# A change to a kernel

A Trainium2 kernel in raw Bass. Each change is traced through the code before it is run; then its result is given, and at the end why.

## The inputs

From the reference program:

~~~python
kernel_name = 'mk_flamingo_gated_d1_seqx_r2_8a8de3'
~~~

The reference program's inputs, by name, type and shape:

~~~text
x: float32 [8, 224, 2048]
ctx_1024: float32 [8, 750, 512]
mask_SxS2_ff0: float32 [224, 750]
g_xattn: float32 [1]
g_ffn: float32 [1]
L0_ffn_Wq: float32 [64, 2048]
L0_ffn_Wr: float32 [48, 64]
L0_ffn_aux_keys: float32 [512, 64]
L0_ffn_aux_values: float32 [512, 2048]
L0_ffn_Wvd: float32 [128, 2048]
L0_ffn_Wvu: float32 [2048, 128]
L0_ffn_Wu1: float32 [512, 2048]
L0_ffn_bu1: float32 [512]
L0_ffn_Wu2: float32 [1, 512]
L0_ffn_bu2: float32 [1]
L0_ffn_gate_w1: float32 []
L0_ffn_gate_bias: float32 []
L0_ffn_log_rel: float32 [512]
~~~

## The kernel

This version passes the check below. Parts that the changes do not touch are left out, as marked.

~~~python
from contextlib import ExitStack
import concourse.bass as bass
from concourse import mybir
ALU = mybir.AluOpType
ACT = mybir.ActivationFunctionType
AX = mybir.AxisListType
F32 = mybir.dt.float32
BF16 = mybir.dt.bfloat16
BATCH, SEQ, HID = 8, 224, 2048
CTX, CDIM = 750, 512
HEADS, KV = 32, 8
REP = HEADS // KV
D = HID // HEADS
GW = REP * D
TOP = 128
REST = SEQ - TOP
QUAD = TOP // REP
NB = REST // QUAD
NCH = 6
CW = 768
LAST = CTX - 5 * 128
MAIN = 512
MID = CTX - MAIN
GROUPS = BATCH * KV
PAIRS = GROUPS // 2
UNITS = REP + NB
NU = GROUPS * UNITS
EPS = 1e-5
BOT, RDIM, NSLOT, TOPK, VB, F1 = 64, 48, 512, 8, 128, HID // 4
KC = HID // 128
# ... lines 31 to 34 left out
STAGE_SLOTS = 3
LATE_STATS = {1: (4, 5), 2: (6, 7), 3: (8, 9), 4: (10, 11), 5: (12, 13)}
EARLY = 3
EARLY_AT = GROUPS - 1 - 4 * EARLY
LOG_STEP = 6
WVU_PIECES = range(4, 8)
FINISH = {8: (0, 1), 9: (2, 3), 10: (4, 5), 11: (6, 7), 12: (8, 9), 13: (10,), 14: (11, 12, 13)}
GATES = (range(0, 7), range(7, 9), range(9, 10), range(10, 11), range(11, 12), range(12, 13))
# ... lines 43 to 57 stand in the diff
        def sb(name, shape, dt=F32):
            return ctx.enter_context(nc.sbuf_tensor(name, shape, dt))
        def pb(name, shape):
            return ctx.enter_context(nc.psum_tensor(name, shape, F32))
        def sem(name):
            return ctx.enter_context(nc.semaphore(name))
# ... lines 64 to 68 left out
        gathered = sb("gathered", [QUAD, NB, REP, 6])
# ... lines 70 to 80 left out
        ln_scale = sb("ln_scale", [128, 1 + NB])
        ln_bias = sb("ln_bias", [128, 1 + NB])
# ... lines 83 to 115 left out
        def carve(phase, shape, dt=F32):
            words = 1
            for n in shape[1:]:
                words *= n
            words = words * (2 if dt == BF16 else 4) // 4
            at = used[phase]
            used[phase] = at + words
            assert used[phase] <= (KEEP if phase == "keep" else KEEP + SHARED), (phase, used[phase])
            ap = arena[0:shape[0], at:at + words]
            ap = ap.bitcast(BF16) if dt == BF16 else ap
            if len(shape) == 3:
                ap = ap.rearrange("p (a b) -> p a b", a=shape[1])
            elif len(shape) == 4:
                ap = ap.rearrange("p (a b c) -> p a b c", a=shape[1], b=shape[2])
            elif len(shape) == 5:
                ap = ap.rearrange("p (a b c d) -> p a b c d", a=shape[1], b=shape[2], c=shape[3])
            return ap
        xa = carve("keep", [128, BATCH, HID])
        w1_raw = carve("keep", [128, KC, F1])
        w1_lo = carve("keep", [128, KC, F1], BF16)
        wq_cat = carve("keep", [128, KC, 2 * BOT], BF16)
        keys_raw = carve("keep", [128, NSLOT])
        rk_aug = carve("keep", [128, NSLOT])
        wq_at = used["keep"]
        wq_raw = carve("keep", [128, KC, BOT])
# ... lines 141 to 143 left out
        mask_sb = carve("attention", [128, 1 + NB, CTX])
        s_sb = carve("attention", [128, RING, CW])
        p_sb = carve("attention", [128, RING, CW])
        p_lo = carve("attention", [128, RING, CW], BF16)
# ... lines 148 to 158 stand in the diff
        h_lo = carve("ffn", [128, 4, 4, 128], BF16)
        stage_at = used["ffn"] + 3 * HID
        x2b = carve("ffn", [128, B_TILES, HID])
        slots = arena[:, stage_at:stage_at + STAGE_SLOTS * (2 * NSLOT + 2 * VB)].rearrange("p (s n) -> p s n", s=STAGE_SLOTS)
        av_stage = slots[:, :, 0:2 * NSLOT].rearrange("p s (k n) -> p s k n", k=2)
        wvd_stage = slots[:, :, 2 * NSLOT:2 * NSLOT + 2 * VB].rearrange("p s (k n) -> p s k n", k=2)
        v2 = carve("ffn", [128, 4, VB])
        b1_rows = carve("ffn", [128, F1])
        w2_rows = carve("ffn", [128, F1])
        w_rows = carve("ffn", [128, NSLOT])
        w_t = carve("ffn", [128, 4, 128])
        z_cat = carve("ffn", [128, TILES, 2, 128], BF16)
        carve("ffn", [128, 264])
        q_aug = carve("ffn", [128, 128])
        q_cat = carve("ffn", [128, 128], BF16)
        rel_rows = carve("ffn", [128, NSLOT])
        q_tmp = carve("ffn", [128, BOT])
        q_rows = carve("ffn", [128, BOT])
        g_rows = carve("ffn", [128, F1])
        wvu = carve("ffn", [128, HID])
        psum = pb("psum", [128, 8, 512])
        flat_ps = psum[:, :, :].rearrange("p b n -> p (b n)")
# ... lines 181 to 190 stand in the diff
            return range(0, 4) if n % 2 == 0 else range(2, NCH)
        def mid_chunks(n):
            return range(4, NCH) if n % 2 == 0 else range(0, 2)
        consts_set = sem("consts_set")
# ... lines 195 to 220 left out
        rest_normed = sem("rest_normed")
        rest_first = sem("rest_first")
        top_second = sem("top_second")
# ... lines 224 to 236 stand in the diff
        turned = sem("turned")
        evac_a = sem("evac_a")
        evac_v = sem("evac_v")
# ... lines 240 to 312 left out
        def place(k):
            window, m = divmod(k, UNITS)
            return window, m
# ... lines 316 to 329 stand in the diff
            else:
                eng.wait_ge(evac_a, evacs_before(n + 1, False))
        def rows_of(t):
            return xa[:, t, :] if t < BATCH else x2b[:, t - BATCH, :]
# ... lines 334 to 341 left out
        TAIL = FINISH[TILES]
        TAIL_SEQ = (7, 0, 1, 3, 4, 5, 2, 7, 0, 1, 3, 4)
        TAIL_BANKS = {(u, n): TAIL_SEQ[4 * i + n] for i, u in enumerate(TAIL) for n in range(4)}
        def tail_user(u, n):
            at = 4 * TAIL.index(u) + n
            users = [k for k in range(at) if TAIL_SEQ[k] == TAIL_SEQ[at]]
# ... lines 348 to 350 left out
        FIRST = -2 * UNITS
        TO_CLOSE = 2
        @block.sync
        def _(sp):
            def load_rest(b):
                sp.dma_start(xb[:, b % 3], x_rest[b]).then_inc(rest_loaded[b % 3], 16)
            def load_top(b):
                sp.dma_start(xa[:, b, :], x_top[b]).then_inc(top_loaded[b], 16)
            def load_k(g):
                for part in range(2):
                    sp.dma_start(k_raw[D * part:D * part + D, g % 2, :], k_t[g]).then_inc(k_loaded[g % 2], 16)
# ... lines 362 to 371 left out
            def spill_rest(b):
                sp.wait_ge(x_added, KV * (b + 1))
                for r in range(REP):
                    for j in range(NB):
                        at = b * REST + j * QUAD
                        sp.dma_start(spill[at:at + QUAD].rearrange("i (g r d) -> i g r d", g=KV, r=REP)[:, :, r, :],
                                     xb[QUAD * r:QUAD * r + QUAD, b % 3, j].rearrange("i (g d) -> i g d", g=KV)).then_inc(spilled[b % 3], 16)
# ... lines 379 to 391 left out
            for dst, src in ((wr_t[:, :], wr), (wr_rows[:, :], wr_rows_in), (scal, scalars), (keys_raw[0:BOT, :], keys_t), (keys_raw[BOT:128, :], keys_t)):
                sp.dma_start(dst[:], src).then_inc(small_loaded, 16)
            sp.wait_ge(pads_set, 1)
            sp.dma_start(rk_aug[BOT:BOT + 1, :], log_rel).then_inc(rel_loaded, 16)
            for window in range(GROUPS):
                b, g = window // KV, window % KV
                if window + 2 < GROUPS:
                    sp.wait_ge(v_split, window + 1)
                    load_v(window + 2)
                    sp.wait_ge(scored, UNITS * (window + 1))
# ... lines 402 to 410 left out
                if g == 2 and b + 2 < BATCH:
                    if b >= 1:
                        sp.wait_ge(spilled[(b + 2) % 3], 16 * REP * NB * ((b - 1) // 3 + 1))
                    load_rest(b + 2)
            def load_piece(i):
                slot = i % STAGE_SLOTS
                sp.dma_start(av_stage[:, slot], av_t[i]).then_inc(v2_loaded[slot], 16)
                sp.dma_start(wvd_stage[:, slot], wvd_t[i]).then_inc(v2_loaded[slot], 16)
            for b in (BATCH - 2, BATCH - 3):
                sp.wait_ge(spilled[b % 3], 16 * REP * NB * (b // 3 + 1))
            sp.dma_start(wvu, wvu_t).then_inc(wvu_loaded, 16)
            sp.wait_ge(scored, NU)
# ... lines 423 to 428 left out
            sp.wait_ge(spilled[(BATCH - 1) % 3], 16 * REP * NB * ((BATCH - 1) // 3 + 1))
# ... lines 430 to 445 left out
        def _(pool):
# ... lines 447 to 459 left out
            for q in range(REP):
                pool.wait_ge(quad_set, q + 1)
                pool.affine_select(out=quad[:, :].rearrange("p (r i) -> p r i", r=REP), in_=quad[:, :].rearrange("p (r i) -> p r i", r=REP),
                                   compare_op=ALU.not_equal, fill=1.0 / REP, base=-QUAD * q, pattern=[[0, REP], [-1, QUAD]],
                                   channel_multiplier=1).then_inc(quad_set, 1)
            def root(i, cols):
# ... lines 466 to 469 left out
                else:
                    pool.wait_ge(rest_spread, 16 * REP * (i - 1))
                    pool.wait_ge(top_merged, i)
                pool.tensor_scalar(ln_ve[:, cols], ln_mv[:, cols, 1], EPS, float(D), ALU.add, ALU.mult).then_inc(ln_ve_done, 1)
            def factors(i, cols):
# ... lines 475 to 480 left out
                if i >= 3:
                    pool.wait_ge(rest_normed, NB * (i - 2))
                pool.tensor_tensor(ln_scale[:, cols], ln_ve[:, cols], ln_half[:, cols], ALU.pow).then_inc(ln_scale_done, 1)
                pool.wait_ge(ln_scale_done, 2 * i + 1)
# ... lines 485 to 496 stand in the diff
                ins.then_inc(small_step, 1)
                pool.wait_ge(small_step, steps[0])
            def root2(first, last):
                cols = slice(first, last)
                pool.wait_ge(mv2_done, last)
                small(pool.tensor_tensor(ga[:, cols], mv_all[:, cols, 1], eps_col[:, cols], ALU.add))
                pool.tensor_tensor(rstd_all[:, cols], ga[:, cols], half_col[:, cols], ALU.pow).then_inc(rstd2_done, last - first)
            whole = slice(0, 1 + NB)
# ... lines 505 to 518 stand in the diff
                if 0 <= n < NU:
# ... lines 520 to 528 stand in the diff
                    pool.tensor_tensor(v_lo[:, g % 2], v_raw[:, g % 2], v_hi[:, g % 2, :, 0:D],
                                       ALU.subtract).then_inc(v_split, 1)
                if m == 2 and window == -1:
                    pool.tensor_scalar(xn_top[:, 1, :], xa[:, 0, 2 * GW:4 * GW], ln_scale[:, 0:1], ln_bias[:, 0:1],
                                       ALU.mult, ALU.add).then_inc(top_second, 1)
                if m == 0 and window >= 0 and window % KV == 3 and window // KV + 1 < BATCH:
                    root(window // KV + 2, whole)
                if m == 1 and window >= 0 and window % KV == 3 and window // KV + 1 < BATCH:
                    factors(window // KV + 2, whole)
                if m == 0 and 4 <= window < 4 + KC:
                    i = window - 4
                    pool.wait_ge(w1_loaded[i // 4], 16)
                    pool.tensor_tensor(w1_lo[:, i, :], w1_raw[:, i, :], high(w1_raw[:, i, :]), ALU.subtract).then_inc(w1_split, 1)
                if window == GROUPS - 2 and m == 4:
                    root2(0, EARLY)
                if m == 0 and 20 <= window < 22:
                    i = window - 20
                    pool.wait_ge(wq_hi_done, 1)
                    pool.tensor_tensor(wq_cat[:, 8 * i:8 * i + 8, BOT:2 * BOT], wq_raw[:, 8 * i:8 * i + 8, :], wq_cat[:, 8 * i:8 * i + 8, 0:BOT],
                                       ALU.subtract).then_inc(wq_split, 1)
            pool.wait_ge(keys_hi_done, 1)
            pool.wait_ge(rk_summed, 1)
            pool.tensor_scalar(keys_raw, keys_raw, float(BOT) ** -0.5, None, ALU.mult).then_inc(keys_split, 1)
            pool.wait_ge(keys_split, 1)
            pool.tensor_tensor(keys_lo[:, :], keys_raw, keys_hi[:, :], ALU.subtract).then_inc(keys_split, 1)
            for t in range(EARLY, TILES):
                root2(t, t + 1)
                if t in WVU_PIECES:
                    n = t - WVU_PIECES[0]
                    cols = slice(512 * n, 512 * n + 512)
# ... lines 559 to 561 left out
                    pool.tensor_tensor(wvu_lo[:, cols], wvu[:, cols], high(wvu[:, cols]), ALU.subtract).then_inc(wvu_split, 1)
            pool.wait_ge(rstd2_done, TILES)
            small(pool.tensor_tensor(ga[:, :], rstd_all[:, :], rstd_all[:, :], ALU.mult))
            pool.tensor_tensor(log_var[:, :], ga[:, :], mv_all[:, :, 1], ALU.mult).then_inc(log_in_done, 1)
# ... lines 566 to 570 left out
            pool.tensor_tensor(base_bias[:, :], gb[:, :], minus_one[:, :], ALU.mult).then_inc(base_ready, 1)
# ... lines 572 to 581 left out
            for tiles in GATES:
                cols = slice(tiles[0], tiles[-1] + 1)
# ... lines 584 to 589 left out
                small(pool.tensor_scalar(ga[:, cols], gb[:, cols], scal_neg[:, 1:2], scal_neg[:, 2:3], ALU.mult, ALU.add))
                sigmoid(cols)
                small(pool.tensor_scalar(gb[:, cols], ga[:, cols], EARLY_EXIT, None, ALU.is_ge))
                small(pool.tensor_tensor(aux_scale[:, cols], ga[:, cols], gb[:, cols], ALU.mult))
                pool.wait_ge(weighed, tiles[-1] + 1)
                small(pool.tensor_tensor(gb[:, cols], wsum_all[:, cols], minus_one[:, cols], ALU.pow))
                small(pool.tensor_tensor(ga[:, cols], gb[:, cols], aux_scale[:, cols], ALU.mult))
                pool.tensor_scalar(aux_scale[:, cols], ga[:, cols], tanh_gf[:, 0:1], None, ALU.mult).then_inc(gate_ready, len(tiles))
# ... lines 598 to 601 left out
            pool.tensor_scalar(last_col[:, 7:8], ga[:, u:u + 1], tanh_gf[:, 0:1], None, ALU.mult).then_inc(factor_ready, 1)
        @block.scalar
        def _(act):
# ... lines 605 to 607 left out
            def norm_top(pair):
                b, at = pair // 4, pair % 4 * 2 * GW
                act.wait_ge(ln_done, b + 2 if b else 1)
                act.activation(xn_top[:, pair % 2, :], xa[:, b, at:at + 2 * GW], ACT.Identity, bias=ln_bias[:, 0:1],
# ... lines 612 to 634 stand in the diff
                if 0 <= n < NU and not evac_on_dve(n):
                    act.wait_ge(turned, n + 1)
                    act.activation(p_sb[:, n % RING, :], flat_ps[:, turned_at(n):turned_at(n) + CW], ACT.Copy).then_inc(evac_a, 1)
                n = k + 4
                if 0 <= n < NU:
                    act.wait_ge(maxed, n + 1)
                    act.activation(s_sb[:, n % RING, 0:CTX], s_sb[:, n % RING, 0:CTX], ACT.Exp, bias=neg_max[:, n % 4, :],
                                   scale=-1.0).then_inc(exped, 1)
                g = window + 1
                if m == 0 and 0 <= g < GROUPS:
                    act.wait_ge(v_loaded[g % 2], 16 * (g // 2 + 1))
                    if g >= 2:
                        act.wait_ge(valued, UNITS * (g - 1))
                    else:
                        act.wait_ge(v_ones_set, 1)
                    act.activation(v_hi[:, g % 2, :, 0:D], v_raw[:, g % 2], ACT.Copy).then_inc(v_hi_done, 1)
                pair = window // 2 + 1
# ... lines 652 to 658 stand in the diff
                        norm_top(4 * (window // KV) + 1 + window % KV)
                    elif later < BATCH and window % KV == 3:
                        norm_top(4 * later)
                    elif later < BATCH and window % KV in (4, 5, 6):
# ... lines 663 to 665 left out
                if window == 2 and m == 2:
                    act.wait_ge(small_loaded, 80)
                    act.activation(tanh_gf[:, :], scal[:, 0:1], ACT.Tanh).then_inc(gf_tanh, 1)
                    act.activation(keys_hi[:, :], keys_raw, ACT.Copy, scale=float(BOT) ** -0.5).then_inc(keys_hi_done, 1)
                if window == 3 and m == 2:
                    act.wait_ge(weights_loaded, 16)
                    act.activation(wq_cat[:, :, 0:BOT], wq_raw, ACT.Copy).then_inc(wq_hi_done, 1)
                if k in (NU - 4, NU - 3):
                    round_h(0, k - (NU - 4))
            def base(u):
                act.wait_ge(base_ready, 1)
                act.activation(rows_of(u), rows_of(u), ACT.Identity, bias=base_bias[:, u:u + 1],
                               scale=base_scale[:, u:u + 1]).then_inc(base_done, 1)
            def query_lo(t):
# ... lines 680 to 682 left out
                act.activation(q_tmp, psum[:, 3, BOT:2 * BOT], ACT.Copy).then_inc(q_half, 1)
# ... lines 684 to 686 left out
            def query_hi(t):
# ... lines 688 to 690 left out
                act.activation(q_cat[0:BOT, :], q_aug[0:BOT, :], ACT.Copy).then_inc(q_cat_hi, 1)
# ... lines 692 to 694 left out
            def weigh(t):
                act.wait_ge(selected, t + 1)
                act.activation(w_rows, w_rows, ACT.Exp, bias=neg_top[:, :], scale=-1.0, accum_out=wsum_all[:, t:t + 1]).then_inc(weighed, 1)
            def copy_w(t):
                act.wait_ge(w_turned, t + 1)
                act.activation(w_t, psum[:, 6, :].rearrange("p (m n) -> p m n", m=4), ACT.Copy).then_inc(w_t_ready, 1)
            def round_z(t):
                act.wait_ge(z_summed, t + 1)
                act.activation(z_cat[:, t, 0, :], psum[:, 6, 0:128], ACT.Copy).then_inc(z_ready, 1)
# ... lines 704 to 706 left out
            act.wait_ge(spilled[(BATCH - 3) % 3], 16 * REP * NB * ((BATCH - 3) // 3 + 1))
            act.activation(g_rows[0:RDIM, :], psum[0:RDIM, 5, :], ACT.Copy, scale=float(RDIM) ** -0.5).then_inc(rk_ready, 1)
            round_h(1, 0)
            act.wait_ge(route_summed, 1)
            act.activation(rk_aug[0:BOT, :], psum[0:BOT, 4, :], ACT.Copy).then_inc(tables_ready, 1)
# ... lines 712 to 715 left out
            for t in range(1, TILES):
                if t + 1 <= TILES:
                    round_h(t, 3)
                if t == 1:
                    act.wait_ge(v2_piece, KC // 2)
                    act.activation(v2, psum[:, 6, :].rearrange("p (m n) -> p m n", m=4), ACT.Copy).then_inc(v2_ready, 1)
# ... lines 722 to 726 left out
                if t == LOG_STEP:
                    act.wait_ge(log_in_done, 1)
                    act.activation(log_var[:, :], log_var[:, :], ACT.Ln, bias=1.0).then_inc(log_var_done, 1)
# ... lines 730 to 737 left out
                if t == 1:
                    act.wait_ge(spilled[(BATCH - 1) % 3], 16 * REP * NB * ((BATCH - 1) // 3 + 1))
# ... lines 740 to 748 left out
            act.activation(last_col[:, 0:1], learned[:, TILES - 1:TILES], ACT.Exp, bias=scal_neg[:, 3:4], scale=-1.0).then_inc(last_exped, 1)
            round_z(TILES - 1)
            act.wait_ge(last_clipped, 1)
            act.activation(last_col[:, 4:5], last_col[:, 3:4], ACT.Exp, bias=scal_neg[:, 2:3], scale=scal_neg[:, 1:2]).then_inc(last_exped, 1)
# ... lines 753 to 757 left out
        def _(pe):
            pe.wait_ge(ident_ready, 1)
            def turn_first(i):
                pe.wait_ge(top_normed, 1)
# ... lines 762 to 768 stand in the diff
                if pair == 1:
                    pe.wait_ge(top_second, 1)
                else:
                    pe.wait_ge(top_normed, pair)
                if pair >= 4:
# ... lines 774 to 780 stand in the diff
            def turn_rows(pair, turns, bank):
                at = pair % 4 * 2 * D
                for i, turn in enumerate(turns):
                    if turn < 2:
                        src = xn_top[:, pair % 2, turn * 128:turn * 128 + 128]
                    elif turn < 2 + NB:
                        src = xn_rest[:, turn - 2, at:at + 2 * D]
                    else:
# ... lines 789 to 826 stand in the diff
                    pe.wait_ge(pads_zero, 1)
                if n >= 2:
                    evac_wait(pe, n - 2)
                for c in main_chunks(n):
                    at = turned_at(n) + c * 128
                    pe.transpose(flat_ps[:, at:at + 128], s_sb[:, n % RING, c * 128:(c + 1) * 128], ident[:, :])
            def turn_mid(n):
                if n >= 1:
                    evac_wait(pe, n - 1)
                for c in mid_chunks(n):
                    at = turned_at(n) + c * 128
                    mm = pe.transpose(flat_ps[:, at:at + 128], s_sb[:, n % RING, c * 128:(c + 1) * 128], ident[:, :])
                mm.then_inc(turned, 1)
            def value(n):
                g, m = n // UNITS, n % UNITS
                u = g % 2
                if m == 0:
# ... lines 844 to 850 stand in the diff
                for c in range(NCH):
                    rows = chunk_rows(c)
                    hi = high(p_sb[0:rows, n % RING, c * 128:(c + 1) * 128])
                    pe.matmul(o, hi, v_hi[0:rows, u, c, :], start=(c == 0), stop=False, skip_group_check=True)
                    pe.matmul(o[:, 0:D], hi, v_lo[0:rows, u, c, :], start=False, stop=False, skip_group_check=True)
                pe.wait_ge(p_split, n + 1)
                for c in range(NCH):
                    rows = chunk_rows(c)
                    lo = p_lo[0:rows, n % RING, c * 128:(c + 1) * 128]
                    mm = pe.matmul(o, lo, v_hi[0:rows, u, c, :], start=False, stop=(c == NCH - 1), skip_group_check=True)
                mm.then_inc(valued, 1)
            def turn_h(t, j):
                pe.wait_ge(h_staged, 4 * t + j + 1)
                if t == 0 and j == 0:
                    pe.wait_ge(maxed, NU)
                if t >= 1 or j >= 2:
                    pe.wait_ge(h_split, 4 * t + j - 1)
                for k in range(4):
                    mm = pe.transpose(psum[:, j % 2, k * 128:(k + 1) * 128], h_rows[:, j % 2, k * 128:(k + 1) * 128], ident[:, :])
                mm.then_inc(h_turned, 1)
            def sum_wide(t, j, halves=range(2)):
# ... lines 872 to 877 left out
                for kk in range(2 * halves[0], 2 * halves[-1] + 2):
                    k = 4 * j + kk
                    for n, (h, w) in enumerate(((h_hi, high(w1_raw[:, k, :])), (h_hi, w1_lo[:, k, :]), (h_lo, high(w1_raw[:, k, :])))):
                        mm = pe.matmul(psum[:, 2, :], h[:, j, kk, :], w, start=(k == 0 and n == 0), stop=(k == KC - 1 and n == 2))
                if 1 in halves:
                    mm.then_inc(w1_quarter, 1)
            def sum_query(t, j):
                pe.wait_ge(h_split, 4 * t + j + 1)
                if t == 0 and j == 0:
                    pe.wait_ge(wq_split, 2)
                    pe.wait_ge(evac_a, evacs_before(NU, False))
                if j == 0 and t >= 1:
                    pe.wait_ge(q_ready, t)
                for kk in range(4):
                    k = 4 * j + kk
                    pe.matmul(psum[:, 3, 0:2 * BOT], h_hi[:, j, kk, :], wq_cat[:, k, :], start=(k == 0), stop=False, skip_group_check=True)
                    mm = pe.matmul(psum[:, 3, 0:BOT], h_lo[:, j, kk, :], wq_cat[:, k, 0:BOT], start=False, stop=(k == KC - 1),
                                   skip_group_check=True)
                mm.then_inc(query_quarter, 1)
            turn_first(0)
            pe.wait_ge(quad_set, 1 + REP)
            pe.wait_ge(own_merged, 1)
# ... lines 900 to 919 stand in the diff
                    turn_q(window)
                if k in (-3, -2):
                    turn_first(k + 4)
            def sum_v2(pieces):
                for i in pieces:
                    pe.wait_ge(v2_loaded[i % STAGE_SLOTS], 32 * (1 + i // STAGE_SLOTS))
                    for kk in range(2):
                        for m in range(4):
                            mm = pe.matmul(psum[:, 6, m * 128:(m + 1) * 128], av_stage[:, i % STAGE_SLOTS, kk, m * 128:(m + 1) * 128],
                                           wvd_stage[:, i % STAGE_SLOTS, kk, :], start=(i == 0 and kk == 0 and m == 0),
                                           stop=(i == KC // 2 - 1 and kk == 1), skip_group_check=True)
                    mm.then_inc(v2_piece, 1)
            def aux_part(t, i):
                part = finish_part(t, i)
                if part is None:
                    return
                u, n = part
# ... lines 937 to 941 left out
                bank = TAIL_BANKS.get((u, n), 7)
# ... lines 943 to 955 left out
                cols = slice(512 * n, 512 * n + 512)
                for first, (z, w) in enumerate(((0, high(wvu[:, cols])), (0, wvu_lo[:, cols]), (1, high(wvu[:, cols])))):
                    mm = pe.matmul(aux_ps(u, n), z_cat[:, u, z, :], w, start=(first == 0), stop=(first == 2))
                mm.then_inc(aux_summed, 1)
            def turn_w(t):
# ... lines 961 to 965 left out
                for m in range(4):
                    mm = pe.transpose(psum[:, 6, m * 128:(m + 1) * 128], w_rows[:, m * 128:(m + 1) * 128], ident[:, :])
                mm.then_inc(w_turned, 1)
            def sum_z(t):
                pe.wait_ge(w_t_ready, t + 1)
                for m in range(4):
                    mm = pe.matmul(psum[:, 6, 0:128], v2[:, m, :], w_t[:, m, :], start=(m == 0), stop=(m == 3))
                mm.then_inc(z_summed, 1)
# ... lines 974 to 999 left out
            pe.wait_ge(x_added, GROUPS)
# ... lines 1001 to 1056 left out
        def _(dve):
            dve.memset(s_sb[:, :, CTX:CW], 0.0).then_inc(pads_zero, 1)
            dve.memset(v_hi[:, :, :, :], 1.0).then_inc(v_ones_set, 1)
            dve.memset(rk_aug[:, :], 0.0).then_inc(pads_set, 1)
            def top_stats(b, c):
                if c == 0:
                    dve.wait_ge(top_loaded[b], 16)
                ins = dve.bn_stats(stats_top[:, c, :], xa[:, b, 512 * c:512 * c + 512])
                if c == 3:
                    ins.then_inc(top_summed, 1)
            def rest_stats(b, j):
                if j == 0:
                    dve.wait_ge(rest_loaded[b % 3], 16 * (b // 3 + 1))
                ins = dve.bn_stats(stats_rest[:, j, :], xb[:, b % 3, j, :])
# ... lines 1071 to 1073 left out
                dve.wait_ge(top_summed, b + 1)
                dve.bn_aggr(ln_mv[:, 0, :], stats_top[:, :, :]).then_inc(top_merged, 1)
            def merge_rest(b):
                dve.wait_ge(rest_gathered, 16 * REP * b)
# ... lines 1078 to 1095 stand in the diff
            for j in range(NB):
                rest_stats(0, j)
            dve.wait_ge(rest_summed, 1)
# ... lines 1099 to 1105 stand in the diff
            dve.tensor_tensor(own_sq[:, :], own_dev[:, :], own_dev[:, :], ALU.mult).then_inc(own_step, 1)
            dve.wait_ge(own_step, 2)
            dve.tensor_tensor(own_sum[:, :], own_sq[:, :], own_mv[:, :, 1], ALU.add).then_inc(own_step, 1)
            dve.tensor_copy(ln_mv[:, 1:1 + NB, 0], psum[:, 5, 0:NB])
# ... lines 1110 to 1113 left out
            def add_part(g, units):
                b, slot = g // KV, g % KV
                o = mix_ps[:, g % 2, 0:UNITS * (D + 1)].rearrange("p (m e) -> p m e", m=UNITS)
                if units[0] == 0:
                    dve.wait_ge(valued, UNITS * (g + 1))
                    inverse = mix_ps[:, g % 2, 512 - UNITS:512]
                    dve.reciprocal(inverse, o[:, :, D]).then_inc(den_done, 1)
                    dve.wait_ge(den_done, 2 * g + 1)
                    dve.tensor_scalar(r_den[:, :], inverse, tanh_gx[:, 0:1], None, ALU.mult).then_inc(den_done, 1)
# ... lines 1123 to 1129 stand in the diff
                if units[-1] == UNITS - 1:
                    ins.then_inc(x_added, 1)
            def stats_of(t):
                if t >= BATCH:
# ... lines 1134 to 1146 left out
            def stage_h(t, j):
                rows = rows_of(t)
# ... lines 1149 to 1152 left out
                dve.tensor_scalar(h_rows[:, j % 2, :], rows[:, 512 * j:512 * j + 512], mv_all[:, t, 0:1], rstd_all[:, t:t + 1],
                                  ALU.subtract, ALU.mult).then_inc(h_staged, 1)
            def next_stats(window, m):
# ... lines 1156 to 1160 left out
                b, at = divmod(window + 5, KV)
                b += 1
                if m == 2 and window >= 3 and b < BATCH and at < NB:
                    rest_stats(b, at)
                elif m == 2 and window >= 3 and b < BATCH and at < NB + 4:
                    top_stats(b, at - NB)
            def split_h(t, j):
                dve.wait_ge(h_hi_done, 4 * t + j + 1)
                dve.tensor_tensor(h_lo[:, j], psum[:, j % 2, :].rearrange("p (k n) -> p k n", k=4), h_hi[:, j],
                                  ALU.subtract).then_inc(h_split, 1)
            for k in range(FIRST, NU + TO_CLOSE):
                window, m = place(k)
                n = k + 4
                if n == REP:
# ... lines 1175 to 1180 stand in the diff
                n = k + 2
                if 0 <= n < NU and evac_on_dve(n):
                    dve.wait_ge(turned, n + 1)
                    dve.tensor_copy(p_sb[:, n % RING, :], flat_ps[:, turned_at(n):turned_at(n) + CW]).then_inc(evac_v, 1)
                if m == 0 and window >= 1:
                    add_part(window - 1, range(0, 3))
                if m == 1 and window >= 1:
                    add_part(window - 1, range(3, UNITS))
                pair = window // 2 + 1
# ... lines 1190 to 1203 stand in the diff
                    if window % KV == 2 and m == 2:
                        merge_top(b)
                        merge_rest(b)
                if m == 2 and EARLY_AT <= window < EARLY_AT + 4 * EARLY:
                    u, c = divmod(window - EARLY_AT, 4)
# ... lines 1209 to 1215 left out
                if k == NU - 5:
                    stage_h(0, 0)
                    stage_h(0, 1)
                if k in (NU - 3, NU - 2):
                    split_h(0, k - (NU - 3))
                    stage_h(0, k - (NU - 3) + 2)
            dve.wait_ge(x_added, GROUPS)
            for b in range(BATCH - 3, BATCH - 1):
                dve.wait_ge(spilled[b % 3], 16 * REP * NB * (b // 3 + 1))
# ... lines 1225 to 1227 left out
            def dot(t):
                dve.wait_ge(gelu_done, t + 1)
                dve.tensor_tensor_reduce(g_rows, g_rows, w2_rows, 1.0, 0.0, ALU.mult, ALU.add, learned[:, t:t + 1]).then_inc(dotted, 1)
            def select(t, between=None):
# ... lines 1232 to 1245 left out
                dve.scalar_tensor_tensor(w_rows, w_rows, -1.0e30, rel_rows, ALU.mult, ALU.add).then_inc(logits_done, 1)
                dve.wait_ge(logits_done, t + 1)
                dve.tensor_tensor_reduce(w_rows, psum[:, 5, :], w_rows, -1.0, 3.4e38, ALU.add, ALU.min, neg_top[:, :]).then_inc(selected, 1)
            def preact(t):
# ... lines 1250 to 1254 left out
                dve.tensor_tensor(g_rows, psum[:, 2, :], b1_rows, ALU.add).then_inc(preact_done, 1)
            def join_query(t):
# ... lines 1257 to 1259 left out
                dve.tensor_tensor(q_rows, psum[:, 3, 0:BOT], q_tmp, ALU.add).then_inc(q_joined, 1)
# ... lines 1261 to 1265 left out
            def split_query(t):
                dve.wait_ge(q_cat_hi, t + 1)
                dve.tensor_tensor(q_cat[BOT:128, :], q_aug[0:BOT, :], q_cat[0:BOT, :], ALU.subtract).then_inc(q_cat_done, 1)
            def finish(t, i):
                part = finish_part(t, i)
# ... lines 1271 to 1278 left out
                rows = rows_of(u)[:, 512 * n:512 * n + 512]
                dve.scalar_tensor_tensor(rows, aux_ps(u, n), aux_scale[:, u:u + 1], rows, ALU.mult, ALU.add).then_inc(y_added, 1)
            def split_z(t):
                dve.wait_ge(z_ready, t + 1)
                dve.tensor_tensor(z_cat[:, t, 1, :], psum[:, 6, 0:128], z_cat[:, t, 0, :], ALU.subtract).then_inc(z_split, 1)
# ... lines 1284 to 1308 left out
            for t in range(1, TILES):
# ... lines 1310 to 1332 left out
                if t == LOG_STEP:
                    dve.wait_ge(log_var_done, 1)
                    dve.tensor_reduce(log_sum[:, :], log_var[:, :], AX.X, ALU.add).then_inc(log_summed, 1)
# ... lines 1336 to 1348 left out
                if t == LOG_STEP:
                    dve.wait_ge(mean_summed, 1)
                    dve.tensor_scalar(log_mean[:, :], psum[:, 7, 0:1], 1.0 / ROWS, 1e-6, ALU.mult, ALU.add).then_inc(mean_scaled, 1)
# ... lines 1352 to 1354 left out
            done = [0]
            def last(ins):
                done[0] += 1
                ins.then_inc(last_step, 1)
                dve.wait_ge(last_step, done[0])
# ... lines 1360 to 1384 left out
def kernel(**inputs):
# ... lines 1386 to 1391 left out
    c, xs, mk = a["ctx_1024"], a["x"], a["mask_SxS2_ff0"]
# ... lines 1393 to 1431 left out
~~~

## The check

Each version is built for the chip and then run in the instruction-level simulator with its race detector on. The run must end, and the outputs must be finite and agree with the reference within bounds. A version can fail by a data race, a semaphore race, a deadlock, NaN or inf, wrong values, a read of memory that it has not written, or a refusal by the build. The simulator fills memory that was never written with NaN and refuses most reads of bytes that still belong to an earlier tile.

## Change 1, to the kernel above

~~~diff
--- before.py
+++ after.py
@@ -43,15 +43,16 @@
 ONE_EXP_CAP = 80.0
 EULER = 2.718281828459045
 RING = 3
+DVE_EVACS = (1, 7)
 def high(ap):
     return ap.bitcast(BF16)[..., 1::2]
 def chunk_rows(c):
     return LAST if c == NCH - 1 else 128
 def evac_on_dve(n):
-    return False
+    return n % (2 * UNITS) in DVE_EVACS
 def evacs_before(n, on_dve):
-    whole, part = divmod(n, UNITS)
-    return sum(whole + (1 if m < part else 0) for m in range(UNITS) if evac_on_dve(m) == on_dve)
+    whole, part = divmod(n, 2 * UNITS)
+    return sum(whole + (1 if m < part else 0) for m in range(2 * UNITS) if evac_on_dve(m) == on_dve)
 def flamingo_block(nc, x_top, x_rest, k_t, v_rows, mask, g_x, av_t, wvd_t, w1_t, wq_t, wr, wr_rows_in, keys_t, log_rel, rel, b1, w2, wvu_t,
                    scalars, spill, out):
     with ExitStack() as ctx:
@@ -148,11 +149,11 @@
         xn_top = carve("attention", [128, 2, 2 * GW])
         xn_rest = carve("attention", [128, NB, KV * D])
         k_raw = carve("attention", [128, 2, CTX])
-        k_lo = carve("attention", [128, 2, CTX], BF16)
+        carve("attention", [128, CTX])
         v_raw = carve("attention", [128, 2, NCH, D])
         v_hi = carve("attention", [128, 2, NCH, D + 1], BF16)
         v_lo = carve("attention", [128, 2, NCH, D], BF16)
-        q_t = carve("attention", [128, 2, 2, UNITS, 128], BF16)
+        q_t = carve("attention", [128, 2, UNITS, 128])
         xb = carve("attention", [128, 3, NB, KV * D])
         h_rows = carve("ffn", [128, 2, 512])
         h_hi = carve("ffn", [128, 4, 4, 128], BF16)
@@ -181,10 +182,7 @@
         mix_ps = psum[:, 6:8, :]
         def score_at(n):
             return 0 if n % 2 == 0 else 2 * 512 - MID
-        def score_cols(n, main):
-            if n % 2 == 0:
-                return slice(0, MAIN) if main else slice(MAIN, CTX)
-            return slice(MID, CTX) if main else slice(0, MID)
+        SCORE_STEPS = ((slice(512, 750), slice(238, 476)), (slice(0, 274), slice(476, 750)), (slice(274, 512), slice(0, 238)))
         def turned_at(n):
             return 3 * 512 + n % 2 * CW
         def main_chunks(n):
@@ -224,13 +222,12 @@
         spilled = [sem(f"spilled{i}") for i in range(3)]
         k_loaded = [sem("k_loaded0"), sem("k_loaded1")]
         v_loaded = [sem("v_loaded0"), sem("v_loaded1")]
-        k_split = sem("k_split")
         v_hi_done = sem("v_hi_done")
         v_split = sem("v_split")
         q_turned = sem("q_turned")
-        q_hi_done = sem("q_hi_done")
-        q_hi_own = sem("q_hi_own")
-        q_split = sem("q_split")
+        q_first = sem("q_first")
+        q_copied = sem("q_copied")
+        middle_written = sem("middle_written")
         scored = sem("scored")
         maxed = sem("maxed")
         exped = sem("exped")
@@ -316,14 +313,14 @@
         def turned_slot(n):
             u, m = n // UNITS % 2, n % UNITS
             if m < REP:
-                return m % 2, (0 if u == 0 else 5) + m // 2
-            return u, 2 + (m - REP)
+                return (0 if u == 0 else 5) + m // 2
+            return 2 + (m - REP)
+        def crossed(cols):
+            return cols.rearrange("p (q a d) -> p q a d", a=2, d=D)
         def turn_range(window):
             return range(0, 4) if window % 2 == 0 else range(4, 7)
         FIRST_TURNS = (range(0, 2), range(2, 5), range(5, 7))
         FIRST_BANK = (1, 0, 1)
-        def queries_before(pair):
-            return 4 * pair + 2 if pair else 0
         def evac_wait(eng, n):
             if evac_on_dve(n):
                 eng.wait_ge(evac_v, evacs_before(n + 1, True))
@@ -485,12 +482,6 @@
                 pool.tensor_tensor(ln_neg[:, cols], ln_mv[:, cols, 0], ln_scale[:, cols], ALU.mult).then_inc(ln_scale_done, 1)
                 pool.wait_ge(ln_scale_done, 2 * i + 2)
                 pool.tensor_tensor(ln_bias[:, cols], ln_neg[:, cols], ln_minus[:, cols], ALU.mult).then_inc(ln_done, 1)
-            def split_k(g):
-                pool.wait_ge(k_loaded[g % 2], 32 * (g // 2 + 1))
-                if g >= 2:
-                    pool.wait_ge(scored, UNITS * (g - 1))
-                pool.tensor_tensor(k_lo[:, g % 2, :], k_raw[:, g % 2, :], high(k_raw[:, g % 2, :]),
-                                   ALU.subtract).then_inc(k_split, 1)
             steps = [0]
             def small(ins):
                 steps[0] += 1
@@ -505,14 +496,18 @@
             top_col, rest_cols = slice(0, 1), slice(1, 1 + NB)
             root(0, top_col)
             factors(0, top_col)
-            split_k(0)
             root(1, rest_cols)
             factors(1, rest_cols)
             pool.wait_ge(ln_done, 2)
             for cols, done in ((slice(0, 2 * D), rest_first), (slice(2 * D, KV * D), rest_widened)):
                 for j in range(NB):
-                    pool.tensor_scalar(xn_rest[:, j, cols], xb[:, 0, j, cols], ln_scale[:, 1 + j:2 + j], ln_bias[:, 1 + j:2 + j],
-                                       ALU.mult, ALU.add).then_inc(done, 1)
+                    scale, bias = ln_scale[:, 1 + j:2 + j], ln_bias[:, 1 + j:2 + j]
+                    if j == 1:
+                        dst, src = crossed(xn_rest[:, j, cols]), crossed(xb[:, 0, j, cols])
+                        pool.tensor_scalar(dst[:, :, 1, :], src[:, :, 0, :], scale, bias, ALU.mult, ALU.add)
+                        pool.tensor_scalar(dst[:, :, 0, :], src[:, :, 1, :], scale, bias, ALU.mult, ALU.add).then_inc(done, 1)
+                    else:
+                        pool.tensor_scalar(xn_rest[:, j, cols], xb[:, 0, j, cols], scale, bias, ALU.mult, ALU.add).then_inc(done, 1)
             for k in range(FIRST, NU):
                 window, m = place(k)
                 n = k + 2
@@ -520,9 +515,6 @@
                     evac_wait(pool, n)
                     pool.tensor_tensor(p_lo[:, n % RING, :], p_sb[:, n % RING, :], high(p_sb[:, n % RING, :]),
                                        ALU.subtract).then_inc(p_split, 1)
-                g = window + 2
-                if m == 5 and 1 <= g < GROUPS:
-                    split_k(g)
                 g = window + 1
                 if m == 2 and 0 <= g < GROUPS:
                     pool.wait_ge(v_hi_done, g + 1)
@@ -612,23 +604,25 @@
                                scale=ln_scale[:, 0:1]).then_inc(top_normed, 1)
             def norm_rest(b, j):
                 act.wait_ge(ln_done, b + 2)
-                act.activation(xn_rest[:, j, :], xb[:, b % 3, j, :], ACT.Identity, bias=ln_bias[:, 1 + j:2 + j],
-                               scale=ln_scale[:, 1 + j:2 + j]).then_inc(rest_normed, 1)
+                scale, bias = ln_scale[:, 1 + j:2 + j], ln_bias[:, 1 + j:2 + j]
+                if j == 1:
+                    dst, src = crossed(xn_rest[:, j, :]), crossed(xb[:, b % 3, j, :])
+                    act.activation(dst[:, :, 1, :], src[:, :, 0, :], ACT.Identity, bias=bias, scale=scale)
+                    act.activation(dst[:, :, 0, :], src[:, :, 1, :], ACT.Identity, bias=bias, scale=scale).then_inc(rest_normed, 1)
+                else:
+                    act.activation(xn_rest[:, j, :], xb[:, b % 3, j, :], ACT.Identity, bias=bias, scale=scale).then_inc(rest_normed, 1)
             def round_h(t, j):
                 act.wait_ge(h_turned, 4 * t + j + 1)
                 if t >= 1:
                     act.wait_ge(w1_quarter, 4 * (t - 1) + j + 1)
                 act.activation(h_hi[:, j], psum[:, j % 2, :].rearrange("p (k n) -> p k n", k=4), ACT.Copy).then_inc(h_hi_done, 1)
-            def round_q(bank, pair, half, turns, count):
-                act.wait_ge(q_turned, count)
-                act.activation(q_t[D * half:D * half + D, pair % 2, half, turns[0]:turns[-1] + 1, :],
-                               mix_ps[D * half:D * half + D, bank, 0:128 * len(turns)].rearrange("p (t n) -> p t n", n=128),
-                               ACT.Copy).then_inc(q_hi_done, 1)
-            def round_first(i):
-                for half in range(2):
-                    round_q(FIRST_BANK[i], 0, half, FIRST_TURNS[i], i + 1)
+            def copy_first(i):
+                turns = FIRST_TURNS[i]
+                act.wait_ge(q_turned, i + 1)
+                act.activation(q_t[:, 0, turns[0]:turns[-1] + 1, :],
+                               mix_ps[:, FIRST_BANK[i], 0:128 * len(turns)].rearrange("p (t n) -> p t n", n=128), ACT.Copy).then_inc(q_first, 1)
             norm_top(0)
-            round_first(0)
+            copy_first(0)
             for k in range(FIRST, NU):
                 window, m = place(k)
                 n = k + 2
@@ -652,7 +646,7 @@
                 if m == 4 and 1 <= pair < PAIRS:
                     act.wait_ge(q_turned, window + 4)
                 if k in (-3, -2):
-                    round_first(k + 4)
+                    copy_first(k + 4)
                 later = (window - 3) // KV + 1
                 if m == 6 and window >= 1:
                     if window % KV in (1, 2):
@@ -762,7 +756,7 @@
                 if i == 1:
                     pe.wait_ge(rest_first, NB)
                 if i == 2:
-                    pe.wait_ge(q_split, 2)
+                    pe.wait_ge(q_first, 1)
                 turn_rows(0, FIRST_TURNS[i], FIRST_BANK[i])
             def turn_q(window):
                 pair = window // 2 + 1
@@ -774,7 +768,7 @@
                     pe.wait_ge(rest_normed, NB * (pair // 4 - 1) + (2 if pair % 4 == 0 and window % 2 == 0 else NB))
                 if window == 0:
                     pe.wait_ge(rest_widened, NB)
-                    pe.wait_ge(q_split, 6)
+                    pe.wait_ge(q_first, 3)
                 if window >= 1:
                     pe.wait_ge(x_added, window)
                 turn_rows(pair, turn_range(window), (window + 1) % 2)
@@ -789,38 +783,30 @@
                         src = xn_top[:, pair % 2, GW + (turn - 5) * 128:GW + (turn - 5) * 128 + 128]
                     mm = pe.transpose(mix_ps[:, bank, i * 128:(i + 1) * 128], src, ident[:, :])
                 mm.then_inc(q_turned, 1)
-            def score_main(n):
-                g, m = n // UNITS, n % UNITS
-                pair = g // 2
-                half, turn = turned_slot(n)
-                if m == 0:
-                    pe.wait_ge(k_split, g + 1)
-                if g % 2 == 0 and m in (0, 1):
-                    pe.wait_ge(q_split, queries_before(pair) + m + 1)
-                if pair == 0 and (g, m) == (0, REP):
-                    pe.wait_ge(q_split, 3)
-                if pair == 0 and g == 1 and m in (0, 1):
-                    pe.wait_ge(q_split, 5 + m)
-                if pair > 0 and (g % 2, m) in ((0, UNITS - 1), (1, 1)):
-                    pe.wait_ge(q_split, queries_before(pair) + 3 + half)
-                if n >= 2:
-                    pe.wait_ge(maxed, n - 1)
-                for i in range(2):
-                    cols = score_cols(n, True)
-                    kk = high(k_raw[:, g % 2, cols]) if i == 0 else k_lo[:, g % 2, cols]
-                    pe.matmul(flat_ps[:, score_at(n) + cols.start:score_at(n) + cols.stop], q_t[:, pair % 2, half, turn, :], kk,
-                              start=(i == 0), stop=(i == 1))
-            def score_mid(n):
-                g = n // UNITS
-                half, turn = turned_slot(n)
-                if n >= 1:
-                    pe.wait_ge(maxed, n)
-                for i in range(2):
-                    cols = score_cols(n, False)
-                    kk = high(k_raw[:, g % 2, cols]) if i == 0 else k_lo[:, g % 2, cols]
-                    mm = pe.matmul(flat_ps[:, score_at(n) + cols.start:score_at(n) + cols.stop], q_t[:, g // 2 % 2, half, turn, :], kk,
-                                   start=(i == 0), stop=(i == 1))
-                mm.then_inc(scored, 1)
+            def score_pair(a):
+                pair, at = divmod(a, 2 * UNITS)
+                for n in (a, a + 1):
+                    g = n // UNITS
+                    if n % UNITS == 0:
+                        pe.wait_ge(k_loaded[g % 2], 32 * (g // 2 + 1))
+                if pair == 0 and at in (0, REP, REP + 2):
+                    pe.wait_ge(q_first, {0: 1, REP: 2, REP + 2: 3}[at])
+                if pair >= 1 and at in (0, REP + 2):
+                    pe.wait_ge(q_copied, 2 * pair - 1 if at == 0 else 2 * pair)
+                if a >= 2:
+                    pe.wait_ge(maxed, a)
+                for i, step in enumerate(SCORE_STEPS):
+                    for half in range(2):
+                        n = a + half
+                        rows, cols = slice(D * half, D * half + D), step[half]
+                        if i == 2 and half == 1:
+                            pe.wait_ge(middle_written, a // 2 + 1)
+                        mm = pe.matmul(flat_ps[:, score_at(n) + cols.start:score_at(n) + cols.stop], q_t[rows, pair % 2, turned_slot(n), :],
+                                       k_raw[rows, n // UNITS % 2, cols], start=True, stop=True)
+                        if i == 0 and half == 0:
+                            mm.then_inc(middle_written, 1)
+                        if i == 2:
+                            mm.then_inc(scored, 1)
             def turn_main(n):
                 pe.wait_ge(exped, n + 1)
                 if n == 0:
@@ -844,7 +830,10 @@
                     pe.wait_ge(v_split, g + 1)
                     if g >= 2:
                         pe.wait_ge(x_added, g - 1)
-                    pe.wait_ge(q_split, min(2 * g + 6, 4 * PAIRS + 2) if g else 4)
+                    if g == 0:
+                        pe.wait_ge(q_first, 2)
+                    else:
+                        pe.wait_ge(q_copied, min(g, GROUPS - 2))
                 evac_wait(pe, n)
                 at = m * (D + 1)
                 o = mix_ps[:, g % 2, at:at + D + 1]
@@ -900,20 +889,18 @@
             pe.matmul(psum[:, 5, 0:NB], quad[:, :], own_mv[:, :, 0], start=True, stop=True).then_inc(own_averaged, 1)
             for k in range(FIRST, NU):
                 window, m = place(k)
+                if k % 2 == 0 and 0 <= k + 4 < NU:
+                    score_pair(k + 4)
                 if 0 <= k + 2 < NU:
                     turn_main(k + 2)
                     turn_mid(k + 2)
-                if 0 <= k + 5 < NU:
-                    score_main(k + 5)
                 if k >= 0:
                     value(k)
                 if k in (NU - 4, NU - 3):
                     turn_h(0, k - (NU - 4))
                 if k == NU - 2:
                     sum_wide(0, 0)
-                if 0 <= k + 5 < NU:
-                    score_mid(k + 5)
-                if k + 5 == 0:
+                if k + 4 == 0:
                     pe.wait_ge(own_step, 3)
                     pe.matmul(psum[:, 3, 0:NB], quad[:, :], own_sum[:, :], start=True, stop=True).then_inc(own_spread, 1)
                 if m == 2 and 1 <= window // 2 + 1 < PAIRS:
@@ -1078,18 +1065,6 @@
                 for j in range(NB):
                     ins = dve.bn_aggr(mv_rest[:, j, :], gathered[:, j, :, :])
                 ins.then_inc(rest_merged, 1)
-            def split_q(bank, pair, half, turns, count):
-                if pair == 0:
-                    dve.wait_ge(q_hi_done, count)
-                else:
-                    dve.wait_ge(q_hi_own, count - 6)
-                dve.tensor_tensor(q_t[D - D * half:2 * D - D * half, pair % 2, half, turns[0]:turns[-1] + 1, :],
-                                  mix_ps[D * half:D * half + D, bank, 0:128 * len(turns)].rearrange("p (t n) -> p t n", n=128),
-                                  q_t[D * half:D * half + D, pair % 2, half, turns[0]:turns[-1] + 1, :],
-                                  ALU.subtract).then_inc(q_split, 1)
-            def split_first(i):
-                for half in range(2):
-                    split_q(FIRST_BANK[i], 0, half, FIRST_TURNS[i], 2 * i + half + 1)
             for c in range(4):
                 top_stats(0, c)
             merge_top(0)
@@ -1099,7 +1074,6 @@
             for j in range(NB):
                 ins = dve.bn_aggr(own_mv[:, j, :], stats_rest[:, j, :])
             ins.then_inc(own_merged, 1)
-            split_first(0)
             dve.wait_ge(own_averaged, 1)
             dve.tensor_tensor(own_dev[:, :], own_mv[:, :, 0], psum[:, 5, 0:NB], ALU.subtract).then_inc(own_step, 1)
             dve.wait_ge(own_step, 1)
@@ -1123,7 +1097,8 @@
                     dve.wait_ge(den_done, 2 * g + 2)
                 for m in units:
                     if m < REP:
-                        xs = xa[:, b, slot * GW + m * D:slot * GW + m * D + D]
+                        at = slot * GW + (m ^ g % 2) * D
+                        xs = xa[:, b, at:at + D]
                     else:
                         xs = xb[:, b % 3, m - REP, slot * D:slot * D + D]
                     ins = dve.scalar_tensor_tensor(xs, o[:, m, 0:D], r_den[:, m:m + 1], xs, ALU.mult, ALU.add)
@@ -1175,6 +1150,8 @@
                     dve.wait_ge(mask_rest_loaded, 16)
                 if 0 <= n < NU:
                     dve.wait_ge(scored, n + 1)
+                    if n % 2 == 1 and n >= RING:
+                        dve.wait_ge(turned, n - RING + 1)
                     dve.tensor_tensor_reduce(s_sb[:, n % RING, 0:CTX], flat_ps[:, score_at(n):score_at(n) + CTX],
                                              mask_sb[:, max(n % UNITS - REP + 1, 0), :],
                                              -1.0, 3.4e38, ALU.add, ALU.min, neg_max[:, n % 4, :]).then_inc(maxed, 1)
@@ -1190,14 +1167,8 @@
                 if m == 3 and 1 <= pair < PAIRS:
                     turns = turn_range(window)
                     dve.wait_ge(q_turned, window + 4)
-                    for half in range(2):
-                        dve.tensor_copy(q_t[D * half:D * half + D, pair % 2, half, turns[0]:turns[-1] + 1, :],
-                                        mix_ps[D * half:D * half + D, (window + 1) % 2, 0:128 * len(turns)].rearrange("p (t n) -> p t n", n=128)
-                                        ).then_inc(q_hi_own, 1)
-                if m in (4, 5) and 1 <= pair < PAIRS:
-                    split_q((window + 1) % 2, pair, m - 4, turn_range(window), 2 * (window + 3) + m - 4 + 1)
-                if k in (-2, -1):
-                    split_first(k + 3)
+                    dve.tensor_copy(q_t[:, pair % 2, turns[0]:turns[-1] + 1, :],
+                                    mix_ps[:, (window + 1) % 2, 0:128 * len(turns)].rearrange("p (t n) -> p t n", n=128)).then_inc(q_copied, 1)
                 next_stats(window, m)
                 b = window // KV + 1
                 if 0 <= window < GROUPS and b < BATCH:
~~~

### Trace

1. The hunks in order:
   - `DVE_EVACS`, `evac_on_dve`, `evacs_before`: period 14, units 1 and 7 evacuated by VectorE.
   - Arena: `k_lo` becomes 750 unused words, `q_t` becomes fp32 `[128, 2, 7, 128]`.
   - `SCORE_STEPS` replaces `score_cols` (PSUM banks 0 to 2).
   - Semaphores: `k_split`, `q_hi_done`, `q_hi_own`, `q_split` go; `q_first`, `q_copied`, `middle_written` come.
   - `turned_slot` returns one index; `crossed` is added; `queries_before` goes.
   - Pool: `split_k` goes; block j=1 of `xn_rest` is written crossed.
   - ScalarE: `norm_rest` is crossed for j=1; `copy_first` replaces `round_first`.
   - PE: `turn_first`/`turn_q` waits; `score_pair` replaces `score_main`/`score_mid`; `value` waits; loop order.
   - VectorE: `split_q` goes; `add_part` uses `m ^ g % 2`; a `turned` wait precedes the reduce; one copy of queries.

2. Space. `k_lo` took 2*750 bf16 = 750 words, and the filler takes 750. `q_t` took 2*2*7*128 bf16 = 1792 words, now 2*7*128 fp32 = 1792. Nothing moves.

3. Do the operands match their heads? Unit a uses rows 0:64 and a+1 rows 64:128. In group 0, m=0 and 1 use slot 0, heads 0 and 1. In group 1, m=0 is n=7, odd, slot 5, rows 64:128, so head 1; m=1 is n=8, head 0. `(m ^ g % 2) * D` writes those heads. For the rest blocks, n=5 (group 0, j=1) is odd and n=12 (group 1, j=1) is even, the reverse of the feature order; `crossed` swaps exactly that block. n=4, 6 and 11, 13 need no swap. `slice(2 * D, KV * D)` has 384 columns, three pairs of 128, so the rearrangement divides. Both fp32 operands of a matmul start at the same partition, 0 or 64, and `k_raw` holds both copies by `load_k`. Values agree.

4. Query waits. Pair 0: a=0 needs turns 0,1 (`q_first` 1); a=4 needs slots 2,3 (2); a=6 needs slots 4,5 (3). Pair 1: a=14 waits `q_copied` 1 (window 0, turns 0..3); a=20 waits 2 (turns 4..6). Pair 31: a=434 waits 61, a=440 waits 62; copies run for windows 0..61, so the total is 62. `value` for g=1 waits 1, for g=63 waits min(63, 62)=62. For g=0, bank 6 held turn set 1, hence `q_first` 2. Reuse of bank 7 by set 2 waits `q_first` 1. These counts close. Overwriting `q_t[:, pair % 2]` for pair 2 occurs at window 2; its `q_turned` wait follows pair 0's scores on PE.

5. K reuse. `load_k` of window+2 is behind `scored >= 7*(window+1)`; for window 0 that is 7, and unit 6 is the last reader of slot 0. `score_pair(6)` waits `k_loaded` for group 1 as well. Group 63 waits 32*32 on slot 1. With `split_k` gone, no Pool reader of `k_raw` remains.

6. Is the score ring of three safe with units scored in pairs? VectorE overwrites `s_sb[n % 3]`, last read by the transposes of n-3. For n=4, `score_pair(4)` is at k=0, after `turn_mid(1)` at k=-1, and matmuls complete in program order. For n=5, unit 2 is transposed at k=0 after the scores, so `dve.wait_ge(turned, 3)` is what orders it. At n=447 it waits 445, which unit 444 supplies. Closed. `neg_max` of n-4 was read before `exped`, which an earlier `turn_main` waited on.

7. Evacuation. `evacs_before(448, False)` = 32*12 = 384, the number ScalarE makes. Unit 441 is the last on VectorE, count 64; `evac_wait(441)` asks for 64. VectorE writes `p_sb[n % 3]` after `turned n+1`, which on PE follows `value(n-3)`, itself behind `p_split` for n-3. Neither reader is overtaken.

8. Can the start deadlock? PE k=-4: scores 0,1 with `q_first` 1, then `own_step` 3, reached by VectorE before its loop once `own_averaged` arrives. k=-2: `maxed` 2 comes from VectorE k=-3; `exped` 1 from ScalarE k=-4. k=0: `maxed` 4 needs VectorE n=3, which waits `turned` 1, issued by PE at k=-2. In the middle, PE k=100 waits `maxed` 104, that is n=103 at VectorE k=99, behind `turned` 101 from PE k=98. At k=444, no scores remain and `maxed` 448 was available from k=443. No cycle.

9. Banks written by `score_pair`. The even unit begins at 0, the odd at 1024-238 = 786. Step 0: even 512:750, bank 1; odd 1024:1262, bank 2. Step 1: even 0:274, bank 0; odd 1262:1536, bank 2. Step 2: even 274:512, bank 0; odd 786:1024, bank 1. Do two row tiles meet in bank 1? Even step 0 increments `middle_written` and odd step 2 waits `a // 2 + 1`, so PE against PE is ordered. The next pair's step 0 waits `maxed` of both units.

10. Does a VectorE read meet the last write in bank 1? `if i == 2: mm.then_inc(scored, 1)` fires once for half 0, then once for half 1. For a=0, the half 0 matmul raises `scored` to 1. VectorE at n=0 waits `scored, n + 1` = 1; its extra wait applies only to odd n. It then reads `flat_ps[:, 0:750]`, banks 0 and 1. PE's remaining matmul of unit 1 writes 786:1024 of bank 1 on all 128 partitions; its only new wait is `middle_written` 1, already met by PE's own step 0. Nothing makes it finish before the read or start after it.

11. Could `maxed` close this? The pair's wait is `maxed, a`, covering units before a only. The removed `score_mid` had `pe.wait_ge(maxed, n)`, which held the odd unit's bank 1 write until unit n-1 had been read. No replacement covers it. The same holds at a=100: `scored` 101 releases the reduce of 100 while unit 101's bank 1 matmul is outstanding. The bytes 512:750 and 786:1024 are disjoint, but the Trainium skill's PSUM page says VectorE and TensorE in one bank and quadrant collide even on disjoint columns, and that guarding is by bank, not address.

12. Forecast: queries, K, rings, evacuation counts and head swaps close. The open fault is the unordered VectorE read and PE write in bank 1, present from the first pair and in all 224. A bank-level race check should report it before any output is compared. Remaining doubt is whether the detector treats disjoint columns of that bank as a conflict when the two instructions barely overlap.

Verdict before the run: it fails with a data race (chance of passing: 32 in 100).

### Result

The version failed with a data race.

~~~text
PsumBankConflict: PSUM bank conflict (core 0): DVE READ(psum) and the earlier PE WRITE(psum) both use PSUM bank 1, partitions 0-31, and nothing orders them: the earlier instruction is PE instruction #19 and engine DVE is only synchronized with PE instructions through #18.
Prior Instruction I-4639 :  PE Matmult wait:S[middle_written]>=2 out=[dt.float32@psum_set+786:[[4096, 128], [1, 238]]] in=[dt.float32@arena_set+3570232:[[55112, 64], [1, 238]], dt.float32@arena_set+3574152:[[55112, 64], [1, 128]]] start_tensor_calc=True stop_tensor_calc=True tile_size=(64, 128) tile_position=(64, 0)  update:S[scored]++1
Current Instruction I-22346 : DVE TENSOR_TENSOR_REDUCE_ADD_MIN wait:S[scored]>=3 out=[dt.float32@arena_set+36280:[[55112, 128], [1, 750]], dt.float32@neg_max_set+2:[[4, 128], [1, 1]]] in=[dt.float32@psum_set:[[4096, 128], [1, 750]], dt.float32@arena_set+31744:[[55112, 128], [1, 750]], 340000000000000000000000000000000000000, -1] isa_opcode=174 verify=True op_name=TENSOR_TENSOR_REDUCE_ADD_MIN rd1_en=True subdim=0 shape=CustomDveShape.TTSS imm2=0.0 row=1 perf_max=0 stateful=False 
~~~

## Trying a fix

Step 10 found it. In the message VectorE's `scored` >= 3 is unit 2; PE's bank 1 write at 786, 238 wide, is unit 3's. The even reduce must wait for its pair's second increment, 4 here, which PE already issues without needing that reduce.

~~~diff
--- before.py
+++ after.py
@@ -1150,5 +1150,5 @@
                     dve.wait_ge(mask_rest_loaded, 16)
                 if 0 <= n < NU:
-                    dve.wait_ge(scored, n + 1)
+                    dve.wait_ge(scored, n + 2 - n % 2)
                     if n % 2 == 1 and n >= RING:
                         dve.wait_ge(turned, n - RING + 1)
~~~

An even unit now waits for n + 2 and an odd one still for n + 1, so both bank 1 writes of the pair precede either read. `score_pair` issues both units after `maxed` a, so no cycle appears, and the last wait is 448 of 448. The next pair already waits for both reads. What remains is a second fault in the evacuation, query or start-up order hidden by the early stop. Chance of passing: 85 in 100.

The patched version passed the check.

The pass confirms the cause and finds no second fault; the patched version was not run on a chip. The patch cures the fault: it orders the odd unit's last bank 1 write before the even unit's reduce and leaves the odd unit's wait as it was. It gives up the overlap of that reduce with the odd unit's last matmul; PE's interleaving stays.

## Why change 1 failed

The deciding rule is in the Trainium skill's PSUM page: two engines in one bank and quadrant must be ordered, even on disjoint columns. Before the change, `pe.wait_ge(maxed, n)` in `score_mid` held the odd unit's bank 1 write until the even unit had been read.

By that page a chip is at risk too, since an actual overlap raises `PSUM_COLLISION` and mostly corrupts the read. This kernel was not run on a chip.

The trace in hindsight. The forecast of the trace was right. Steps 10 and 11 decided it.

Step 12 is false in "present from the first pair and in all 224": the check stopped at units 2 and 3, after VectorE had passed unit 0, so 223 pairs fit the result. Step 10 is false with it where it says of a=0 "Nothing makes it finish before the read". The likely orderer is `own_spread`, raised by a PE matmul after `score_pair(0)`; the VectorE lines that would wait for it are left out.

Step 12's doubt about disjoint columns is settled: the detector works by bank. The pass of the patched version agrees with steps 2 to 8, which found no other fault.

To carry over. When matmuls of two units are interleaved and their outputs share a PSUM bank, check that the first unit's read is ordered against every write of either unit into that bank and quadrant: the read waits for the write, or the second unit's write waits for the read. Look also for the removed wait that used to hold the second unit's write back.
